# Quantized cross-attention, latent-compressed attention and a ternary gated feed-forward layer

A Trainium2 kernel in raw Bass, and a series of changes to it. Each change is traced through the code, then its result is given.

The kernel gives each engine one instruction stream, and explicit semaphores order every transfer between them through SBUF and PSUM. Keys and values are projected from split 16-bit parts, quantized and used for cross-attention, after which `JOBS` projects the inputs of a second attention with 16 heads. In that head loop the tensor engine writes scores to banks 0 and 1, transposes to banks 2 and 3, value products to banks 4 and 5, and accumulates the output projection in banks 6 and 7. The vector engine takes maxima, normalizes `e2` and stores `oT2`, while the scalar engine computes exponentials and copies `pT2`. Between heads the scalar engine sums the feed-forward weights with `abs_sum` and the vector engine rounds the gate and up weights with 24 `ternary` steps, which the gate and up matmuls wait for.

## The inputs

The reference program's inputs, by name, type and shape:

~~~text
x: float32 [1, 256, 512]
ctx_2048: float32 [1, 4096, 512]
L0_xattn_Wq: float32 [512, 512]
L0_xattn_bq: float32 [512]
L0_xattn_Wkv: float32 [512, 1024]
L0_xattn_bkv: float32 [1024]
L0_xattn_Wp: float32 [512, 512]
L0_xattn_bp: float32 [512]
L0_attn_W_D_Q: float32 [512, 384]
L0_attn_W_U_Q: float32 [384, 2048]
L0_attn_W_Q_R: float32 [384, 1024]
L0_attn_W_D_KV: float32 [512, 128]
L0_attn_W_U_K: float32 [128, 2048]
L0_attn_W_K_R: float32 [512, 1024]
L0_attn_W_U_V: float32 [128, 2048]
L0_attn_W_O: float32 [2048, 512]
L0_ffn_w_gate: float32 [2048, 512]
L0_ffn_w_up: float32 [2048, 512]
L0_ffn_w_down: float32 [512, 2048]
~~~

## The kernel

This version passes the check below. Parts that the changes do not touch are left out, as marked.

~~~python
from contextlib import ExitStack
import math
import numpy as np
import concourse.bass as bass
from concourse import mybir
F32 = mybir.dt.float32
BF16 = mybir.dt.bfloat16
F16 = mybir.dt.float16
I16 = mybir.dt.int16
ALU = mybir.AluOpType
ACT = mybir.ActivationFunctionType
AX = mybir.AxisListType.X
P = 128
D = 512
N = 256
QT = N // P
M = 4096
KC = D // P
H, HD = 16, 32
G = 4
HG = H // G
TOK = 512
STEPS = M // TOK
SLOTS = 2 * HG
UNITS = H * QT
SCW = 1024
NCH = M // SCW
MAGIC = 12582912.0
EPS = 1e-5
F16_TOP = 16384.0
TINY = 1e-30
LN255 = math.log(255.0)
RING = 5
NH, DH, DR = 16, 128, 64
DCQ, DCV = 384, 128
QC = DCQ // P
I = 2048
IB = I // P
def build(nc, x, ctxT, wk, wv, bk, bvT, wq, bq, wp, bp, wdq, wuq, wqr, wdkv, wuk, wkr, wuv, wo,
          wg, wu, wd, ident, identb, rotate, cosT, sinT, had, out):
    with ExitStack() as es:
        sk_dram = nc.dram_tensor("key_scales", [G, P, P], F32).ap()
        ARENA = 208896 // 4
        arena = es.enter_context(nc.sbuf_tensor("arena", [P, ARENA], F32))
        top = [0]
        def at(off, shape, dt=F32):
            n = int(np.prod(shape)) * (2 if dt in (BF16, F16, I16) else 4)
            ap = arena[:, off // 4:(off + n) // 4]
            if dt != F32:
# ... lines 50 to 55 left out
        def place(nbytes):
            off = top[0]
            top[0] += (nbytes + 31) // 32 * 32
            assert top[0] <= ARENA * 4, top[0]
            return off
# ... lines 61 to 72 left out
        def small(shape, dt=F32, name=[0]):
            name[0] += 1
            return es.enter_context(nc.sbuf_tensor(f"small{name[0]}", [P] + shape, dt))
# ... lines 76 to 104 left out
        EXTENTS = 2 + STEPS
# ... lines 106 to 117 left out
        xscale = small([EXTENTS])
        unscale_k = small([STEPS])
        unscale_v = small([STEPS])
        kinv = small([2, 2 * H])
        vmax = small([STEPS])
        sv = small([G])
        vinv = small([G])
        smax = small([2, NCH])
        mfin = small([2])
        ebias = small([2])
        rsum = small([UNITS])
        rinv = small([UNITS])
        ps = es.enter_context(nc.psum_tensor("ps", [P, 8, 512], F32))
        def sem(name):
            return es.enter_context(nc.semaphore(name))
        ld_ctx = [sem(f"ld_ctx{j}") for j in range(STEPS)]
        ld_wkv = [sem("ld_wk"), sem("ld_wv")]
        xst = sem("scale_steps")
        xm, xr_, xs, xhi, xlo = (sem(n) for n in (
            "bound_done", "bound_spread", "split_scale", "high_parts", "low_parts"))
        ld_x, ld_wq, ld_const, ld_bq, ld_bk, ld_id = (sem(n) for n in (
            "ld_x", "ld_wq", "ld_const", "ld_bq", "ld_bk", "ld_ident"))
        ld_skb = [sem(f"ld_skb{b}") for b in range(RING)]
        st_sk = [sem("st_sk_first"), sem("st_sk_rest")]
        chain = sem("dve_chain")
        achain = sem("act_chain")
        s_std, s_xn, s_xnT, s_xnTe, s_q, s_q32, s_qa, s_qs, s_qb, s_q4, s_qT, s_qTe = (sem(n) for n in (
            "std_done", "xn_done", "xnT_psum", "xnT_sbuf", "q_psum", "q_sbuf", "q_biased", "q_scaled", "qb_done",
            "q_repeated", "qT_psum", "qT_sbuf"))
        s_var = sem("var_done")
        kproj, kevac, kmax, kscale, kinvs, kxu, kbt, kbe = (sem(n) for n in (
            "k_projected", "k_evacuated", "k_max", "k_scale", "k_inverse", "k_rounded", "k_turned",
            "k_stored"))
        vscale = sem("v_scales")
        vproj, vevac, vabs, vint, vtr, vsd, vsa = (sem(n) for n in (
            "v_projected", "v_evacuated", "v_absmax", "v_rounded", "v_turned", "v_stored_by_dve", "v_stored_by_act"))
        skt, sktE = sem("sk_turned"), sem("sk_evacuated")
        scs, scu, mf, eb, ex = (sem(n) for n in (
            "scores_psum", "scores_scaled", "max_done", "exp_bias", "exp_done"))
        ri = sem("sum_inverse")
        tp, tdve, tact, pv, pvu = (sem(n) for n in (
            "p_turned", "pT_by_dve", "pT_by_act", "pv_psum", "pv_used"))
        off = o_ctx
        mla = {}
        for name, shape in (("dq", [KC, DCQ]), ("dkv", [KC, DCV]), ("kr", [KC, NH * DR]), ("qr", [QC, NH * DR]),
                            ("uk", [NH * DH]), ("uq", [QC, NH * DH]), ("uv", [NH * DH])):
            mla[name] = at(off, shape)
            off += 4 * int(np.prod(shape))
        assert off <= o_skb
        WCH = 2048
# ... lines 168 to 175 left out
        bp_sb = at(o_ctx + 79872, [D])
        assert off <= o_ctx + 79872 and o_ctx + 81920 == o_skb
        oTx = at(o_skb + 14336, [G, N])
        xn2 = at(o_skb + 18432, [QT, D])
# ... lines 180 to 182 left out
        sin_sb = at(o_skb + 31744, [N])
        wo_sb = at(o_skb, [NH, D])
        tt = [at(o_skb, [QT, I]), at(o_skb + 16384, [QT, I])]
        rest = o_skb + 32768
# ... lines 187 to 218 left out
        MEAN_AT = (0, 10)
        BF = 92
# ... lines 221 to 238 left out
        def rope_after(n):
            r = n - (UQ0 - 1)
            return r if 0 <= r < NROPE else None
        def rope_raw(r):
            return JOBS[KR0 + r][0]
# ... lines 244 to 254 left out
        def pairs(dst, w, src, kc, blocks):
            return [(dst[:, b:b + 2, :], [(lambda k, m=m: w(k, m), src, kc) for m in (b, b + 1)])
                    for b in range(0, blocks, 2)]
# ... lines 258 to 275 left out
        JOBS = jobs()
        NJ = len(JOBS)
        KR0, QR0, UK0, UQ0, V0 = 2, 6, 10, 18, 26
        NROPE = NH // 2
        need_w = {0: ["dq"], 1: ["dkv"], KR0: ["kr"], QR0: ["qr"], UK0: ["uk"], UQ0: ["uq"], V0: ["uv"]}
        block = es.enter_context(nc.Block())
        SLOT_END = UNITS + 3
        ORDER = (2, 3, 0, 1)
        def ctx_extent(j):
            return 1 + j
        E_WV = EXTENTS - 1
        def extent(e):
            if e == 0:
                return wk_stage, wk16
            if e == E_WV:
                return wv_stage, wv16
            tok = slice((e - 1) * TOK, e * TOK)
            return stage[(e - 1) % len(stage)], [part[:, :, tok] for part in ctx16]
        def extent_loaded(e):
            return ld_wkv[0] if e == 0 else ld_wkv[1] if e == E_WV else ld_ctx[e - 1]
        FIRST_V = [(0, j) for j in (4, 5, 6, 7)]
        def value_steps(s):
            if s < 2:
                return [(0, 2 * s), (0, 2 * s + 1)] if s >= 0 else []
            g, j = (s - 2) // STEPS + 1, (s - 2) % STEPS
            return [(g, j)] if g < G else []
        def value_count(g, j):
            return STEPS * g + (j + 1 if g else (j - 4) % STEPS + 1)
        def values_turned_in(s):
            return (s - 2) // SLOTS if s >= 2 and (s - 2) % SLOTS == 0 and (s - 2) // SLOTS < G else None
        def pair_place(m, j, cp):
            b = (j // 4) * 16 + 8 * cp + j % 4
            return m.rearrange("p (h q) -> p q h", h=H)[:, b:b + 5:4, :]
        @block.sync
        def _(sp):
# ... lines 311 to 323 left out
            for j in range(3, STEPS):
                sp.wait_ge(xlo, ctx_extent(j - 3) + 1)
                sp.dma_start(stage[j % 3], ctx[:, :, j * TOK:(j + 1) * TOK]).then_inc(ld_ctx[j], 16)
            sp.wait_ge(sktE, 1)
            sp.dma_start(sk_dram[0], skT[:, 0, :]).then_inc(st_sk[0], 16)
            sp.dma_start(sk_dram.rearrange("g p t -> p g t")[:, 1:G], skT[:, 1:G, :]).then_inc(st_sk[1], 16)
            sp.wait_ge(xlo, ctx_extent(STEPS - 1) + 1)
            sp.wait_ge(st_sk[0], 16)
            for h in range(H):
# ... lines 333 to 366 left out
            for k in range(4):
                sp.wait_ge(tern, 3 * (KC if k < 3 else KC + 2))
                sp.dma_start(wd32[k], wd[:, k]).then_inc(ld_d[k], 16)
            for t in range(QT):
# ... lines 371 to 374 left out
        def _(pe):
            read = {}
            def free(bank):
                if bank in read:
                    pe.wait_ge(*read[bank])
            def spread_max(e):
                if e >= EXTENTS:
                    return
                pe.wait_ge(xm, e + 1)
                if e:
                    pe.wait_ge(xs, e)
                pe.matmul(ps[:, 6, 0:P], xmax[:, e:e + 1].broadcast_to([P, P]), id32[:, :], start=True,
                          stop=True).then_inc(xr_, 1)
            def turn_latents():
                for t in range(QT):
                    pe.wait_ge(s_xn, t + 1)
                    for k in range(KC):
                        last = pe.transpose(ps[:, 4 + t, k * P:(k + 1) * P], xn[:, t, k * P:(k + 1) * P], id32[:, :])
                    last.then_inc(s_xnT, 1)
            def project_queries(t):
                pe.wait_ge(ld_wq, 16)
                pe.wait_ge(s_xnTe, QT)
                for k in range(KC):
                    last = pe.matmul(ps[:, 4 + t, :], xnT[:, k, t * P:(t + 1) * P], wq_sb[:, k, :],
                                     start=(k == 0), stop=(k == KC - 1))
                last.then_inc(s_q, 1)
# ... lines 401 to 412 left out
            def project_keys(j, cp):
                if j:
                    pe.wait_ge(kevac, 2 * (j - 1) + cp + 1)
                for c in (2 * cp, 2 * cp + 1):
                    tok = slice(j * TOK + c * P, j * TOK + (c + 1) * P)
                    for k in range(KC):
                        for i, (cpart, wpart) in enumerate(((0, 0), (0, 1), (1, 0))):
                            last = pe.matmul(ps[:, c, :], ctx16[cpart][:, k, tok], wk16[wpart][:, k, :],
                                             start=(k == 0 and i == 0), stop=(k == KC - 1 and i == 2))
                last.then_inc(kproj, 1)
            def turn_keys(j):
                if not 0 <= j < STEPS:
# ... lines 425 to 428 left out
                else:
                    pe.wait_ge(kbe, 2 * j)
                pe.wait_ge(kxu, 2 * j + 2)
                for half in range(2):
                    for hh in range(8):
                        h = 8 * half + hh
                        last = pe.transpose(ps[:, 4 + half, :].bitcast(BF16)[:, hh * P:(hh + 1) * P],
                                            kint[j % 2][:, h].rearrange("p c d -> p (c d)").bitcast(BF16), idb[:, :])
                    last.then_inc(kbt, 1)
            def turn_scales():
                pe.wait_ge(xs, EXTENTS)
                pe.wait_ge(kscale, 2 * STEPS)
                for g in range(G):
                    last = pe.transpose(ps[:, 6, g * P:(g + 1) * P], skall[:, g * P:(g + 1) * P], id32[:, :])
                last.then_inc(skt, 1)
                read[6] = (sktE, 1)
# ... lines 445 to 455 left out
            def turn_values(g, c):
                free(7)
                pe.wait_ge(vint, NCH * g + c + 1)
                for b in range(8):
                    last = pe.transpose(ps[:, 7, :].bitcast(BF16)[:, b * P:(b + 1) * P],
                                        vb[:, c % 2, b * P:(b + 1) * P].bitcast(BF16), idb[:, :])
                last.then_inc(vtr, 1)
                read[7] = (vsd, 2 * g + c + 1) if c < 2 else (vsa, 2 * g + c - 1)
            def scores(u, k):
# ... lines 465 to 467 left out
                if n == 0:
                    pe.wait_ge(s_qTe, 4)
                    pe.wait_ge(kbe, 2 * STEPS)
                if n >= 2:
                    pe.wait_ge(scu, n - 1)
# ... lines 473 to 480 left out
            def turn_p(u, q):
# ... lines 482 to 484 left out
                if u == 0 and q < 2:
                    pe.wait_ge(kbe, 2 * STEPS)
                free(bank)
                for b in range(8):
# ... lines 489 to 492 left out
            def values(u, q):
# ... lines 494 to 497 left out
                if u % SLOTS == 0:
                    pe.wait_ge(*((vsd if q < 2 else vsa), 2 * (g + 1)))
                pe.wait_ge(*((tact, 2 * u + q + 1) if q < 2 else (tdve, 2 * u + q - 1)))
                for b in range(8 * q, 8 * q + 8):
                    tile = 16 * (b // 16) + 4 * (b % 4) + b // 4 % 4
# ... lines 503 to 513 left out
            for j in range(STEPS):
                pe.wait_ge(xlo, ctx_extent(j) + 1)
                project_keys(j, 0)
                turn_keys(j - 2)
# ... lines 518 to 521 left out
            turn_keys(STEPS - 2)
            pe.wait_ge(xlo, E_WV + 1)
            for i, (g, j) in enumerate(FIRST_V):
                read[i] = (kevac, 2 * STEPS - 1 + i // 2)
# ... lines 526 to 602 left out
            for n, (dst, products) in enumerate(JOBS):
# ... lines 604 to 608 left out
                if n >= 6:
                    pe.wait_ge(pjd if n % 2 else pja, (n - 6) // 2 + 1)
                width = 512 // len(products)
                for b, (lhs, rhs, kc) in enumerate(products):
                    for k in range(kc):
                        last = pe.matmul(ps[:, n % 6, b * width:(b + 1) * width], lhs(k), rhs(k),
                                         start=(k == 0), stop=(k == kc - 1))
                last.then_inc(pj, 1)
                r = rope_after(n)
                if r is not None:
                    pe.wait_ge(pjd if r % 2 else pja, (KR0 + r) // 2 + 1)
                    if r >= 2:
                        pe.wait_ge(rpu, r - 1)
                    for b in range(2):
                        last = pe.matmul(ps[:, 6 + r % 2, b * N:(b + 1) * N], rot_sb, rope_raw(r)[:, b, :],
                                         start=True, stop=True)
                    last.then_inc(rp, 1)
            pe.wait_ge(pja, NJ // 2)
            pe.wait_ge(pjd, NJ // 2)
            def scores2(h):
                if h == 0:
                    pe.wait_ge(rpu, NROPE)
                if h >= 2:
                    pe.wait_ge(ex2, h - 1)
                a = DR * (h % 2)
                for t in range(QT):
                    o = ps[:, h % 2, t * N:(t + 1) * N]
                    q = slice(t * P, (t + 1) * P)
                    pe.matmul(o, qbT[:, h, q], kbT[:, h, :], start=True, stop=False)
                    last = pe.matmul(o, qrT[a:a + DR, h // 2, q], krT[a:a + DR, h // 2, :], start=False, stop=True)
                last.then_inc(sc2, 1)
            def turn2(h):
                pe.wait_ge(pn2, h + 1)
                if h >= 2:
                    pe.wait_ge(pe2, h - 1)
                for kt in range(QT):
                    for t in range(QT):
                        last = pe.transpose(ps[:, 2 + h % 2, kt * N + t * P:kt * N + (t + 1) * P],
                                            e2[:, h % 2, t, kt * P:(kt + 1) * P], id32[:, :])
                last.then_inc(pt2, 1)
            def values2(h):
                pe.wait_ge(pe2, h + 1)
                if h >= 2:
                    pe.wait_ge(as2, h - 1)
                for kt in range(QT):
                    last = pe.matmul(ps[:, 4 + h % 2, 0:N], v2[:, kt, h * DH:(h + 1) * DH], pT2[:, h % 2, kt, :],
                                     start=(kt == 0), stop=(kt == QT - 1))
                if h in MEAN_AT:
                    a = MEAN_AT.index(h)
                    pe.wait_ge(wgs, 4 * (a + 1))
                    pe.wait_ge(ones_s, 1)
                    last = pe.matmul(ps[:, 4 + h % 2, N:N + 4], ones, wsum[:, 4 * a:4 * a + 4], start=True, stop=True)
                last.then_inc(av2, 1)
            def project2(h):
                pe.wait_ge(as2, h + 1)
                if h == 0:
                    pe.wait_ge(ld_wo, 16)
                for t in range(QT):
                    pe.matmul(ps[:, 6 + t, :], oT2[:, h, t * P:(t + 1) * P], wo_sb[:, h, :],
                              start=(h == 0), stop=(h == NH - 1)).then_inc(wo2, 1)
            for i in range(NH + 3):
                if i < NH:
                    scores2(i)
                if 0 <= i - 1 < NH:
                    turn2(i - 1)
                if 0 <= i - 2 < NH:
                    values2(i - 2)
                if i == NH + 2:
                    pe.wait_ge(wgs, 12)
                    pe.matmul(ps[:, 4, N:N + 4], ones, wsum[:, 8:12], start=True, stop=True).then_inc(wdm, 1)
                if 0 <= i - 3 < NH:
                    project2(i - 3)
            pe.wait_ge(ld_const, 48)
            for t in range(QT):
                pe.wait_ge(xis, t + 1)
                for k in range(KC):
                    last = pe.transpose(ps[:, 4 + t, :].bitcast(BF16)[:, k * P:(k + 1) * P],
                                        xi[:, t, k * P:(k + 1) * P], idb[:, :])
                last.then_inc(xit, 1)
            pe.wait_ge(tern, 24)
            pe.wait_ge(xie, QT)
            for n in range(QT * 4):
                t, c = n // 4, n % 4
                if n >= 4:
                    pe.wait_ge(gd, n - 3)
                for b, w in ((0, wgb), (1, wub)):
                    for k in range(KC):
                        last = pe.matmul(ps[:, 4 * b + n % 4, :], xiT[:, k, t * P:(t + 1) * P],
                                         w[k][:, c * 512:(c + 1) * 512], start=(k == 0), stop=(k == KC - 1))
                last.then_inc(gp, 1)
            def hadamard(n):
                pe.wait_ge(ue, n + 1)
                if n >= 2:
                    pe.wait_ge(ye, n - 1)
                else:
                    pe.wait_ge(gd, 7 + n)
                for b in range(4):
                    last = pe.matmul(ps[:, 6 + n % 2, b * P:(b + 1) * P], uT[:, n % 2, b, :], had_sb,
                                     start=True, stop=True)
                last.then_inc(hp, 1)
            def down(t):
# ... lines 710 to 745 left out
        def _(dve):
            linked = [0]
            def link(ins):
                linked[0] += 1
                ins.then_inc(chain, 1)
                dve.wait_ge(chain, linked[0])
            def round_to(dst, src, mark):
                dve.tensor_scalar(dst, src, MAGIC, -MAGIC, ALU.add, ALU.add).then_inc(mark, 1)
# ... lines 754 to 761 left out
            def normalize(src, dst, n):
                dve.wait_ge(s_std, n + 1)
                link(dve.reciprocal(rstd[:, :], rstd[:, :]))
                for t in range(QT):
                    dve.tensor_scalar(dst[:, t, :], src[:, t, :], mv[:, t, 0:1], rstd[:, t:t + 1],
                                      ALU.subtract, ALU.mult).then_inc(s_xn, 1)
            def layernorm(src, dst, n, make=None):
                variance(src, make)
                normalize(src, dst, n)
# ... lines 771 to 779 left out
            def split_max(e):
                if e >= EXTENTS:
                    return
                dve.wait_ge(xr_, e + 1)
                dve.tensor_reduce(xunit[:, e:e + 1], ps[:, 6, 0:P], AX, ALU.max).then_inc(xst, 1)
            def split_guard(e):
                if e >= EXTENTS:
                    return
                dve.wait_ge(xst, 2 * e + 1)
                dve.tensor_scalar(xunit[:, e:e + 1], xunit[:, e:e + 1], TINY, 1.0 / F16_TOP, ALU.max,
                                  ALU.mult).then_inc(xst, 1)
            def split_inverse(e):
# ... lines 792 to 797 left out
                elif e:
                    ins = dve.tensor_scalar(unscale_k[:, e - 1:e], xunit[:, e:e + 1], xunit[:, 0:1], None, ALU.mult)
                ins.then_inc(xs, 1)
            def low_part(e):
                if e >= EXTENTS:
                    return
                src, (high, low) = extent(e)
                dve.wait_ge(xhi, e + 1)
                dve.scalar_tensor_tensor(low, src, xscale[:, e:e + 1], high, ALU.mult, ALU.subtract).then_inc(xlo, 1)
            def key_evacuate(j, cp):
                if not 0 <= j < STEPS:
                    return
                dve.wait_ge(kproj, 2 * j + cp + 1)
                if j == 0 and cp == 0:
                    dve.wait_ge(ld_bk, 16)
                dve.scalar_tensor_tensor(k32[:, cp], ps[:, 2 * cp:2 * cp + 2, :], unscale_k[:, j:j + 1],
                                         bk_sb.unsqueeze(1).broadcast_to([P, 2, D]), ALU.mult, ALU.add).then_inc(kevac, 1)
            def key_max(j, cp):
                if not 0 <= j < STEPS:
                    return
                dve.wait_ge(kevac, 2 * j + cp + 1)
                dve.tensor_reduce(pair_place(skall, j, cp), k32[:, cp].rearrange("p a (h d) -> p a h d", d=HD), AX,
                                  ALU.max, apply_absolute_value=True).then_inc(kmax, 1)
            def key_scale(j, cp):
                if not 0 <= j < STEPS:
                    return
                dve.wait_ge(kmax, 2 * j + cp + 1)
                dve.tensor_scalar(pair_place(skall, j, cp), pair_place(skall, j, cp), 1.0 / 127.0, 1e-8, ALU.mult,
                                  ALU.max).then_inc(kscale, 1)
            def key_inverse(j, cp):
                if not 0 <= j < STEPS:
                    return
                dve.wait_ge(kscale, 2 * j + cp + 1)
                dve.reciprocal(kinv[:, cp, :].rearrange("p (a h) -> p a h", a=2),
                               pair_place(skall, j, cp)).then_inc(kinvs, 1)
            def key_units(j, cp):
                if not 0 <= j < STEPS:
                    return
                dve.wait_ge(kinvs, 2 * j + cp + 1)
                if j >= 2:
                    dve.wait_ge(kbt, 2 * (j - 1))
                dve.tensor_tensor(kint[j % 2][:, :, 2 * cp:2 * cp + 2, :].rearrange("p h a d -> p a h d"),
                                  k32[:, cp].rearrange("p a (h d) -> p a h d", d=HD),
                                  kinv[:, cp, :].rearrange("p (a h) -> p a h", a=2).unsqueeze(3).broadcast_to(
                                      [P, 2, H, HD]), ALU.mult).then_inc(kxu, 1)
            def max_values(g, j):
                n = value_count(g, j)
                dve.wait_ge(vevac, n)
                dve.tensor_reduce(vmax[:, j:j + 1], v32[:, j * TOK:(j + 1) * TOK], AX, ALU.max,
                                  apply_absolute_value=True).then_inc(vabs, 1)
                if n == STEPS * (g + 1):
                    dve.wait_ge(vabs, STEPS * (g + 1))
# ... lines 850 to 860 left out
            def store_values(g, c):
                dve.wait_ge(vtr, NCH * g + c + 1)
                if g and c == 0:
                    dve.wait_ge(pv, NCH * SLOTS * g)
                dve.tensor_copy(vI[:, 8 * c:8 * c + 8, :].rearrange("p a b -> p (a b)"),
                                ps[:, 7, :].bitcast(I16)).then_inc(vsd, 1)
# ... lines 867 to 885 left out
            def score_max(u):
                dve.wait_ge(scu, (u + 1) * NCH)
                dve.tensor_reduce(mfin[:, u % 2:u % 2 + 1], smax[:, u % 2, :], AX, ALU.max).then_inc(mf, 1)
            def exp_bias(u):
                i = (u % QT) * H + u // QT
                dve.wait_ge(mf, u + 1)
                dve.tensor_scalar(ebias[:, u % 2:u % 2 + 1], mfin[:, u % 2:u % 2 + 1], nsq[:, i:i + 1], LN255,
                                  ALU.mult, ALU.add).then_inc(eb, 1)
            def store_pT(u, q):
                dve.wait_ge(tp, NCH * u + q + 1)
                if u:
                    dve.wait_ge(pv, NCH * (u - 1) + q + 1)
                dve.tensor_copy(pT[:, 8 * q:8 * q + 8, :].rearrange("p a b -> p (a b)"),
                                ps[:, 4 + q % 2, :].bitcast(I16)).then_inc(tdve, 1)
            def out_scale(h):
                dve.wait_ge(ex, QT * (h + 1))
                dve.reciprocal(rinv[:, QT * h:QT * (h + 1)], rsum[:, QT * h:QT * (h + 1)]).then_inc(ri, 1)
            def store_out(u):
                h, t = u // QT, u % QT
                dve.wait_ge(ri, h + 1)
                dve.wait_ge(pv, NCH * (u + 1))
                dve.tensor_scalar(o_all[:, t, h * HD:(h + 1) * HD], ps[:, 6, 0:HD], rinv[:, u:u + 1], None,
                                  ALU.mult).then_inc(pvu, 1)
# ... lines 909 to 929 left out
            def prepare_output():
                dve.wait_ge(ld_wp, 32)
                dve.wait_ge(ld_xr, 16)
                for g in range(G):
                    dve.tensor_scalar(wp_sb[:, g, :], wp_sb[:, g, :], sv[:, g:g + 1], None, ALU.mult).then_inc(wpp, 1)
                for t in range(QT):
                    dve.tensor_tensor(xr[:, t, :], xr[:, t, :], bp_sb, ALU.add).then_inc(xrb, 1)
# ... lines 937 to 981 left out
            def residual(t):
                dve.wait_ge(oxp, t + 1)
                dve.wait_ge(xrb, QT)
                return dve.tensor_tensor(x1[:, t, :], ps[:, 2 + t, :], xr[:, t, :], ALU.add)
# ... lines 986 to 994 left out
            for n in range(NJ):
                dst, products = JOBS[n]
                if n % 2:
                    dve.wait_ge(pj, n + 1)
                    if len(products) == 2:
                        dve.tensor_copy(dst, ps[:, n % 6, :].rearrange("p (a b) -> p a b", a=2)).then_inc(pjd, 1)
                    else:
                        dve.tensor_copy(dst, ps[:, n % 6, :]).then_inc(pjd, 1)
                if n == UQ0 - 1:
# ... lines 1004 to 1006 left out
            def ternary(i):
                c, step = i // 3, i % 3
                a, k = c // KC, c % KC
                w = (wg32, wu32)[a][:, k, :]
                if i:
                    dve.wait_ge(tern, i)
                if i % 12 == 0:
                    dve.wait_ge(wgs, 4 * (a + 1))
                if step == 0:
                    dve.tensor_scalar(w, w, winv[:, a:a + 1], MAGIC, ALU.mult, ALU.add).then_inc(tern, 1)
                elif step == 1:
                    dve.tensor_scalar(w, w, MAGIC + 1.0, MAGIC - 1.0, ALU.min, ALU.max).then_inc(tern, 1)
                else:
                    dve.tensor_scalar((wgb, wub)[a][k], w, -MAGIC, None, ALU.add).then_inc(tern, 1)
            def mean_of(a, total):
                link(dve.tensor_scalar(wmean[:, a:a + 1], total, 1.0 / (I * D), EPS, ALU.mult, ALU.max))
                link(dve.reciprocal(winv[:, a:a + 1], wmean[:, a:a + 1]))
            def tern_at(i):
                return i - 3 if 3 <= i < 9 else i - 7 if 13 <= i < 19 else None
            def clip_down(k):
                dve.wait_ge(wdch, k + 1)
                dve.tensor_scalar(wd32[k], wd32[k], MAGIC + 1.0, MAGIC - 1.0, ALU.min, ALU.max).then_inc(wdclip, 1)
            for i in range(NH + 3):
                h = i - 1
                if 0 <= h < NH:
                    dve.wait_ge(ex2, h + 1)
                    link(dve.reciprocal(sum2[:, h % 2, :], sum2[:, h % 2, :]))
                    for t in range(QT):
                        ins = dve.tensor_scalar(e2[:, h % 2, t, :], e2[:, h % 2, t, :], sum2[:, h % 2, t:t + 1],
                                                None, ALU.mult)
                    ins.then_inc(pn2, 1)
                if i < NH:
                    dve.wait_ge(sc2, i + 1)
                    if i >= 2:
                        dve.wait_ge(ex2, i - 1)
                    link(dve.tensor_reduce(nmax2[:, i % 2, :], ps[:, i % 2, :].rearrange("p (t k) -> p t k", t=QT),
                                           AX, ALU.max))
                    dve.tensor_scalar(nmax2[:, i % 2, :], nmax2[:, i % 2, :], -DH ** -0.5, None,
                                      ALU.mult).then_inc(nb2, 1)
                if tern_at(i) is not None:
                    ternary(2 * tern_at(i))
                h = i - 2
                if 0 <= h < NH:
                    dve.wait_ge(av2, h + 1)
                    if h in MEAN_AT:
                        a = MEAN_AT.index(h)
                        link(dve.tensor_reduce(wmean[:, a:a + 1], ps[:, 4 + h % 2, N:N + 4], AX, ALU.add))
                        mean_of(a, wmean[:, a:a + 1])
                    dve.tensor_copy(oT2[:, h, :], ps[:, 4 + h % 2, 0:N]).then_inc(as2, 1)
                if tern_at(i) is not None:
                    ternary(2 * tern_at(i) + 1)
            def scales_of(c):
                link(dve.tensor_scalar(amax[:, c], amax[:, c], EPS, 1.0 / 128.0, ALU.max, ALU.mult))
                link(dve.reciprocal(ascale[:, c], amax[:, c]))
            def to_units(src, t):
                return dve.tensor_scalar(src, src, ascale[:, t:t + 1], MAGIC, ALU.mult, ALU.add)
            def clip(dst, src):
                return dve.tensor_scalar(dst, src, MAGIC + 127.0, -MAGIC, ALU.min, ALU.add)
            def residual2(t):
                dve.wait_ge(wo2, QT * (NH - 1) + t + 1)
                return dve.tensor_tensor(x1[:, t, :], x1[:, t, :], ps[:, 6 + t, :], ALU.add)
            dve.wait_ge(wdm, 1)
# ... lines 1069 to 1073 left out
            for t in range(QT):
                ins = dve.tensor_reduce(amax[:, t:t + 1], xn3[:, t, :], AX, ALU.max, apply_absolute_value=True)
            link(ins)
            scales_of(slice(0, QT))
            for t in range(QT):
                ins = to_units(xn3[:, t, :], t)
            link(ins)
            for t in range(QT):
                clip(xi[:, t, :], xn3[:, t, :]).then_inc(xis, 1)
            for a in range(2):
                ins = dve.tensor_scalar(deq[:, a, :], amax[:, :], wmean[:, a:a + 1], None, ALU.mult)
            link(ins)
            dve.sem_inc(wum, 1)
            for k in range(4):
                clip_down(k)
            def gated(n):
                t, c = n // 4, n % 4
                dve.wait_ge(ga, n + 1)
                dve.scalar_tensor_tensor(tt[0][:, t, c * 512:(c + 1) * 512], ps[:, 4 + n % 4, :],
                                         deq[:, 1, t:t + 1], sil[:, n % 4, :], ALU.mult, ALU.mult).then_inc(gd, 1)
# ... lines 1094 to 1112 left out
        def _(pool):
            def bias_queries():
                pool.wait_ge(ld_bq, 16)
                pool.wait_ge(s_q32, 1)
                pool.tensor_tensor(q32, q32, bq_sb.unsqueeze(1).broadcast_to([P, QT, D]), ALU.add).then_inc(s_qa, 1)
                pool.wait_ge(s_qa, 1)
                pool.tensor_scalar(q32, q32, HD ** -0.5, 0.0, ALU.mult, ALU.add).then_inc(s_qs, 1)
# ... lines 1120 to 1123 left out
            for k in range(4):
                pool.wait_ge(wdclip, k + 1)
                pool.wait_ge(tern, 3 * (KC + (3 if k < 2 else 4)))
                pool.tensor_scalar(wdb[k], wd32[k], 1.0, -MAGIC, ALU.mult, ALU.add).then_inc(wdr, 1)
            for t in range(QT):
# ... lines 1129 to 1131 left out
        def _(act):
            def std(n):
                act.wait_ge(s_var, n + 1)
                act.activation(rstd[:, :], rstd[:, :], ACT.Sqrt).then_inc(s_std, 1)
            def store_latents():
                for t in range(QT):
                    act.wait_ge(s_xnT, t + 1)
                    act.activation(xnT[:, :, t * P:(t + 1) * P], ps[:, 4 + t, :].rearrange("p (k a) -> p k a", k=KC),
                                   ACT.Copy).then_inc(s_xnTe, 1)
            def store_projected_queries():
                act.wait_ge(s_q, QT)
                act.activation(q32, ps[:, 4:4 + QT, :], ACT.Copy).then_inc(s_q32, 1)
            def repeat_queries(t):
                act.wait_ge(s_qb, 1)
                act.activation(qb4[:, t].rearrange("p (h c d) -> p h c d", h=H, c=4),
                               qb[:, t].rearrange("p (h d) -> p h d", h=H).unsqueeze(2).broadcast_to([P, H, 4, HD]),
                               ACT.Copy).then_inc(s_q4, 1)
            def store_queries(r):
                act.wait_ge(s_qT, r + 1)
                act.activation(qT4[:, 4 * r:4 * r + 4, :].rearrange("p h a -> p (h a)"), ps[:, 7, :].bitcast(BF16),
                               ACT.Copy).then_inc(s_qTe, 1)
            def bound(e):
                if e >= EXTENTS:
                    return
                src, (high, low) = extent(e)
                act.wait_ge(extent_loaded(e), 16)
                act.activation(high.bitcast(BF16), src, ACT.Abs, accum_out=xmax[:, e:e + 1]).then_inc(xm, 1)
            def high_part(e):
                if e >= EXTENTS:
                    return
                src, (high, low) = extent(e)
                act.wait_ge(xs, e + 1)
                act.activation(high, src, ACT.Copy, scale=xscale[:, e:e + 1]).then_inc(xhi, 1)
            def store_keys(j):
                if not 0 <= j < STEPS:
                    return
                for half in range(2):
                    act.wait_ge(kbt, 2 * j + half + 1)
                    act.activation(kT[:, 8 * half:8 * half + 8, j, :],
                                   ps[:, 4 + half, :].bitcast(I16).rearrange("p (h a) -> p h a", h=8),
                                   ACT.Copy).then_inc(kbe, 1)
            def store_scales():
                act.wait_ge(skt, 1)
                act.activation(skT, ps[:, 6, :].rearrange("p (g a) -> p g a", g=G), ACT.Copy).then_inc(sktE, 1)
            def store_projected_values(g, j, bank):
# ... lines 1177 to 1179 left out
                else:
                    act.wait_ge(kxu, 2 * STEPS)
                act.activation(v32[:, j * TOK:(j + 1) * TOK], ps[:, bank, :], ACT.Identity,
                               scale=unscale_v[:, j:j + 1], bias=bv_sb[:, g:g + 1]).then_inc(vevac, 1)
            def exponentials(u):
                i = (u % QT) * H + u // QT
                act.wait_ge(eb, u + 1)
                act.activation(p16[u % 2], sc[:, u % 2, :], ACT.Exp, bias=ebias[:, u % 2:u % 2 + 1],
                               scale=sq[:, i:i + 1], accum_out=rsum[:, u:u + 1]).then_inc(ex, 1)
            def store_pT(u, q):
                act.wait_ge(tp, NCH * u + q + 1)
                if u:
                    act.wait_ge(pv, NCH * (u - 1) + q + 1)
                act.activation(pT[:, 8 * q:8 * q + 8, :].rearrange("p a b -> p (a b)"),
                               ps[:, 4 + q % 2, :].bitcast(I16), ACT.Copy).then_inc(tact, 1)
            def store_values(g, c):
                act.wait_ge(vtr, NCH * g + c + 1)
                if g:
                    act.wait_ge(pv, NCH * SLOTS * g)
                act.activation(vI[:, 8 * c:8 * c + 8, :].rearrange("p a b -> p (a b)"),
                               ps[:, 7, :].bitcast(I16), ACT.Copy).then_inc(vsa, 1)
# ... lines 1201 to 1225 left out
            for s in range(UNITS + 2):
# ... lines 1227 to 1236 left out
                if prev:
                    store_pT(s - 1, 0)
                if turned is None and s >= 2:
                    for g, j in steps:
                        store_projected_values(g, j, 7)
# ... lines 1242 to 1253 left out
            for t in range(QT):
                act.wait_ge(s_xnT, QT + t + 1)
                act.activation(xnT2[:, :, t * P:(t + 1) * P], ps[:, 4 + t, :].rearrange("p (k a) -> p k a", k=KC),
                               ACT.Copy).then_inc(s_xnTe, 1)
            def abs_sum(w, column):
                if column:
                    act.wait_ge(wgs, column)
                act.activation(junk, w, ACT.Abs, accum_out=wsum[:, column:column + 1]).then_inc(wgs, 1)
            for n in range(0, NJ, 2):
                dst, products = JOBS[n]
                act.wait_ge(pj, n + 1)
                if len(products) == 2:
                    act.activation(dst, ps[:, n % 6, :].rearrange("p (a b) -> p a b", a=2), ACT.Copy).then_inc(pja, 1)
                else:
                    act.activation(dst, ps[:, n % 6, :], ACT.Copy).then_inc(pja, 1)
                if n in (V0 - 2, V0):
                    act.wait_ge(ld_g, 16)
                    abs_sum(wg32[:, (n - V0 + 2) // 2, :], (n - V0 + 2) // 2)
            for i in range(NH + 1):
                if i < NH:
                    act.wait_ge(nb2, i + 1)
                    if i >= 2:
                        act.wait_ge(pt2, i - 1)
                    for t in range(QT):
                        ins = act.activation(e2[:, i % 2, t, :], ps[:, i % 2, t * N:(t + 1) * N], ACT.Exp,
                                             bias=nmax2[:, i % 2, t:t + 1], scale=DH ** -0.5,
                                             accum_out=sum2[:, i % 2, t:t + 1])
                    ins.then_inc(ex2, 1)
                h = i - 1
                if h >= 0:
                    act.wait_ge(pt2, h + 1)
                    if h >= 2:
                        act.wait_ge(av2, h - 1)
                    act.activation(pT2[:, h % 2, :, :], ps[:, 2 + h % 2, :].rearrange("p (a b) -> p a b", a=QT),
                                   ACT.Copy).then_inc(pe2, 1)
                if i < 2:
                    abs_sum(wg32[:, 2 + i, :], 2 + i)
                elif 7 <= i < 11:
                    act.wait_ge(ld_u, 16)
                    abs_sum(wu32[:, i - 7, :], KC + i - 7)
                elif i in (11, 12, 13, 16):
                    k = min(i - 11, 3)
                    act.wait_ge(ld_d[k], 16)
                    abs_sum(wd32[k], 2 * KC + k)
            std(2)
            act.wait_ge(ones_s, 1)
            act.activation(junk[:, 0:1], ones[:, 0:1], ACT.Silu).then_inc(achain, 1)
            act.wait_ge(achain, 1)
            for t in range(QT):
                act.wait_ge(xit, t + 1)
                act.activation(xiT[:, :, t * P:(t + 1) * P],
                               ps[:, 4 + t, :].bitcast(BF16)[:, 0:D].rearrange("p (k a) -> p k a", k=KC),
                               ACT.Copy).then_inc(xie, 1)
            act.wait_ge(wum, 1)
            for n in range(QT * 4):
# ... lines 1309 to 1311 left out
                act.activation(sil[:, n % 4, :], ps[:, n % 4, :], ACT.Silu,
                               scale=deq[:, 0, n // 4:n // 4 + 1]).then_inc(ga, 1)
            def store_y(n):
                act.wait_ge(hp, n + 1)
                act.activation(y_sb[:, n // 4, (n % 4) * 512:(n % 4 + 1) * 512], ps[:, 6 + n % 2, :], ACT.Copy,
                               scale=I ** -0.5).then_inc(ye, 1)
            for n in range(8):
                act.wait_ge(ut, n + 1)
# ... lines 1320 to 1350 left out
def kernel(x, ctx_2048, L0_xattn_Wq, L0_xattn_bq, L0_xattn_Wkv, L0_xattn_bkv, L0_xattn_Wp, L0_xattn_bp,
# ... lines 1352 to 1356 left out
    def rows(w):
        w = np.asarray(w)
        return np.ascontiguousarray(w.reshape(-1, P, w.shape[-1]).transpose(1, 0, 2))
# ... lines 1360 to 1373 left out
    for name, a in arrays.items():
        a = np.ascontiguousarray(a)
        fed["in_" + name] = a
        ins[name] = nc.dram_tensor("in_" + name, a.shape, mybir.dt.from_np(a.dtype), kind="ExternalInput").ap()
    out = nc.dram_tensor("out_y", (N, D), F32, kind="ExternalOutput").ap()
# ... lines 1379 to 1382 left out
~~~

## The check

Each version is built for the chip and then run in the instruction-level simulator with its race detector on. The run must end, and the outputs must be finite and agree with the reference within bounds. A version can fail by a data race (a PSUM bank conflict among them), a semaphore race, a deadlock, NaN or inf, wrong values, a read of memory that it has not written, or a refusal by the build. The simulator fills memory that was never written with NaN and refuses most reads of bytes that still belong to an earlier tile.

## Change 1, to the kernel above

~~~diff
--- before.py
+++ after.py
@@ -628,15 +628,19 @@
             def scores2(h):
                 if h == 0:
                     pe.wait_ge(rpu, NROPE)
-                if h >= 2:
-                    pe.wait_ge(ex2, h - 1)
-                a = DR * (h % 2)
+                else:
+                    pe.wait_ge(ex2, h)
                 for t in range(QT):
-                    o = ps[:, h % 2, t * N:(t + 1) * N]
                     q = slice(t * P, (t + 1) * P)
-                    pe.matmul(o, qbT[:, h, q], kbT[:, h, :], start=True, stop=False)
-                    last = pe.matmul(o, qrT[a:a + DR, h // 2, q], krT[a:a + DR, h // 2, :], start=False, stop=True)
-                last.then_inc(sc2, 1)
+                    for b in range(2):
+                        pe.matmul(ps[:, b, t * N:(t + 1) * N], qbT[:, h + b, q], kbT[:, h + b, :],
+                                  start=True, stop=False)
+                    for b in range(2):
+                        a = slice(DR * b, DR * (b + 1))
+                        last = pe.matmul(ps[:, b, t * N:(t + 1) * N], qrT[a, h // 2, q], krT[a, h // 2, :],
+                                         start=False, stop=True)
+                        if t == QT - 1:
+                            last.then_inc(sc2, 1)
             def turn2(h):
                 pe.wait_ge(pn2, h + 1)
                 if h >= 2:
@@ -666,18 +670,18 @@
                 for t in range(QT):
                     pe.matmul(ps[:, 6 + t, :], oT2[:, h, t * P:(t + 1) * P], wo_sb[:, h, :],
                               start=(h == 0), stop=(h == NH - 1)).then_inc(wo2, 1)
-            for i in range(NH + 3):
-                if i < NH:
+            for i in range(NH + 4):
+                if i < NH and i % 2 == 0:
                     scores2(i)
-                if 0 <= i - 1 < NH:
-                    turn2(i - 1)
                 if 0 <= i - 2 < NH:
-                    values2(i - 2)
-                if i == NH + 2:
+                    turn2(i - 2)
+                if 0 <= i - 3 < NH:
+                    values2(i - 3)
+                if i == NH + 3:
                     pe.wait_ge(wgs, 12)
                     pe.matmul(ps[:, 4, N:N + 4], ones, wsum[:, 8:12], start=True, stop=True).then_inc(wdm, 1)
-                if 0 <= i - 3 < NH:
-                    project2(i - 3)
+                if 0 <= i - 4 < NH:
+                    project2(i - 4)
             pe.wait_ge(ld_const, 48)
             for t in range(QT):
                 pe.wait_ge(xis, t + 1)
@@ -1269,23 +1273,21 @@
                 if n in (V0 - 2, V0):
                     act.wait_ge(ld_g, 16)
                     abs_sum(wg32[:, (n - V0 + 2) // 2, :], (n - V0 + 2) // 2)
-            for i in range(NH + 1):
-                if i < NH:
-                    act.wait_ge(nb2, i + 1)
-                    if i >= 2:
-                        act.wait_ge(pt2, i - 1)
-                    for t in range(QT):
-                        ins = act.activation(e2[:, i % 2, t, :], ps[:, i % 2, t * N:(t + 1) * N], ACT.Exp,
-                                             bias=nmax2[:, i % 2, t:t + 1], scale=DH ** -0.5,
-                                             accum_out=sum2[:, i % 2, t:t + 1])
-                    ins.then_inc(ex2, 1)
-                h = i - 1
+            for i in range(NH + 2):
+                h = i - 2
                 if h >= 0:
                     act.wait_ge(pt2, h + 1)
                     if h >= 2:
                         act.wait_ge(av2, h - 1)
                     act.activation(pT2[:, h % 2, :, :], ps[:, 2 + h % 2, :].rearrange("p (a b) -> p a b", a=QT),
                                    ACT.Copy).then_inc(pe2, 1)
+                if i < NH:
+                    act.wait_ge(nb2, i + 1)
+                    for t in range(QT):
+                        ins = act.activation(e2[:, i % 2, t, :], ps[:, i % 2, t * N:(t + 1) * N], ACT.Exp,
+                                             bias=nmax2[:, i % 2, t:t + 1], scale=DH ** -0.5,
+                                             accum_out=sum2[:, i % 2, t:t + 1])
+                    ins.then_inc(ex2, 1)
                 if i < 2:
                     abs_sum(wg32[:, 2 + i, :], 2 + i)
                 elif 7 <= i < 11:
~~~

The change has `scores2` compute two heads at once into banks 0 and 1, runs `turn2`, `values2` and `project2` one iteration later, and places the `pT2` copy, now two heads behind, ahead of the exponentials. Two things are to be checked: whether each overwrite of `e2` follows the `turn2` that reads it, and whether the waits on `ex2`, `pn2`, `pe2` and `av2` can all be met.

The exponential of head `i` writes `e2[:, i % 2, t, :]`, the slot that `turn2(i - 2)` reads. In iteration `i` the scalar engine first passes `act.wait_ge(pt2, h + 1)` with `h = i - 2`, so `pt2` is at least `i - 1` and that transpose has finished. Every overwrite therefore follows its reader. Banks 0 and 1 are free too, because `scores2(h)` waits for `ex2` at `h`. The two heads accumulate in separate banks, and the Trainium skill's PSUM page limits what a starting matmul clears to its own bank.

Vector iteration `i` raises `pn2` to `i` and `nb2` to `i + 1` before it waits for `av2` at `i - 1`. That count comes from `values2(i - 2)` in tensor iteration `i + 1`. On the way the tensor engine needs `ex2` at `i + 1` from exponential `i` when `i + 1` is even, `pn2` at `i`, `pe2` at `i - 1` from scalar iteration `i`, and `as2` at `i - 3` from vector iteration `i - 2`. The copy behind that `pe2` needs `turn2(i - 2)`, in tensor iteration `i`, and `av2` at `i - 3`, from tensor iteration `i - 1`. The `abs_sum` of `wd32[3]` in scalar iteration 16 needs `tern` at 18, which vector iteration 15 gives behind `av2` at 14; `values2(13)`, which supplies that count, needs `pe2` at 14 from scalar iteration 15. Each wait points to earlier work, so all can be met.

Verdict: it passes the check.

Result: the version passed the check.

## Change 2, on top of change 1

~~~diff
--- before.py
+++ after.py
@@ -1030,7 +1030,7 @@
             def clip_down(k):
                 dve.wait_ge(wdch, k + 1)
                 dve.tensor_scalar(wd32[k], wd32[k], MAGIC + 1.0, MAGIC - 1.0, ALU.min, ALU.max).then_inc(wdclip, 1)
-            for i in range(NH + 3):
+            for i in range(NH + 4):
                 h = i - 1
                 if 0 <= h < NH:
                     dve.wait_ge(ex2, h + 1)
@@ -1049,7 +1049,7 @@
                                       ALU.mult).then_inc(nb2, 1)
                 if tern_at(i) is not None:
                     ternary(2 * tern_at(i))
-                h = i - 2
+                h = i - 3
                 if 0 <= h < NH:
                     dve.wait_ge(av2, h + 1)
                     if h in MEAN_AT:
~~~

The change lengthens the vector engine's head loop to `NH + 4` iterations and moves its `av2` wait, `mean_of` and `oT2` copy to head `i - 3`. Two things are to be checked: whether `winv` is written before `ternary(0)` and `ternary(12)` read it, and whether the later `as2` increments still let `values2` and `project2` proceed.

In vector iteration 3, `tern_at(3)` is 0, so `ternary(2 * tern_at(i))` is `ternary(0)`, which multiplies by `winv[:, 0:1]`. That column is written by the reciprocal in `mean_of`, called for `h = 0`. With `h = i - 3` this call also falls in iteration 3, but in the section after `ternary(0)`. The wait inside `ternary(0)` is on `wgs` at 4, which two sums in the `JOBS` loop and two in scalar iterations 0 and 1 supply; it does not cover the reciprocal. The Trainium skill's TensorE page calls the vector queue strict FIFO, so the multiply runs first and reads a column of `winv` that has no value.

The same inversion recurs in iteration 13, where `ternary(12)` reads `winv[:, 1:2]` ahead of the section for head 10. Iteration 3 is met first.

The `as2` counts do not stop the kernel earlier. Vector iteration `h + 3` raises `as2` to `h + 1`, after `values2(h)` in tensor iteration `h + 3`. `project2(h)` asks for it in tensor iteration `h + 4`, and `values2(h + 2)` in iteration `h + 5`.

Verdict: it reads memory that it has not written, or goes out of bounds.

Result: the version read memory that it had not written, or went out of bounds.

~~~text
RuntimeError: Attempt to read data for sbuf tensor small29 (id: 35) accessed memory that's uninitialized
~~~

## Change 3, to the kernel above

~~~diff
--- before.py
+++ after.py
@@ -1022,11 +1022,11 @@
                 link(dve.tensor_scalar(wmean[:, a:a + 1], total, 1.0 / (I * D), EPS, ALU.mult, ALU.max))
                 link(dve.reciprocal(winv[:, a:a + 1], wmean[:, a:a + 1]))
             def tern_at(i):
-                return i - 3 if 3 <= i < 9 else i - 7 if 13 <= i < 19 else None
+                return i - 4 if 4 <= i < 10 else i - 8 if 14 <= i < 20 else None
             def clip_down(k):
                 dve.wait_ge(wdch, k + 1)
                 dve.tensor_scalar(wd32[k], wd32[k], MAGIC + 1.0, MAGIC - 1.0, ALU.min, ALU.max).then_inc(wdclip, 1)
-            for i in range(NH + 3):
+            for i in range(NH + 4):
                 h = i - 1
                 if 0 <= h < NH:
                     dve.wait_ge(ex2, h + 1)
~~~

The change makes `tern_at` return each of its values one iteration later and lengthens the vector engine's head loop to `NH + 4` iterations. Two things are to be checked: whether all 24 `ternary` steps are issued in order with `winv` written before its first use, and whether `tern` reaches 18 without depending on the `abs_sum` that waits on `ld_d[3]`.

The loop now runs `i` from 0 to 19. Iterations 4 to 9 issue `ternary(0)` to `ternary(11)`, and iterations 14 to 19 issue `ternary(12)` to `ternary(23)`. Each step after the first waits for `tern` at its own index, so the 24 steps run in order. `mean_of` writes `winv[:, 0:1]` for head 0 in iteration 2 and `winv[:, 1:2]` for head 10 in iteration 12, and its `link` waits for each write. Their first readers, `ternary(0)` and `ternary(12)`, come in iterations 4 and 14. In iteration 19 the guards on `h` and `i < NH` exclude all head work, so only `ternary` steps are issued.

`tern` becomes 18 with `ternary(17)` in iteration 16, behind a wait for `av2` at 15. `values2(14)` supplies it in tensor iteration 16, after `turn2(15)`. These need `pn2` at 16 from the start of vector iteration 16, `pe2` at 15 from scalar iteration 15, and `as2` at 13 from vector iteration 14. The `abs_sum` that waits on `ld_d[3]` stands in scalar iteration 16, behind the copy of head 15. The load is therefore released independently of it.

Verdict: it passes the check.

Result: the version passed the check.
